# A change to a kernel

A Trainium2 kernel in raw Bass. Each change is traced through the code before it is run; then its result is given, and at the end why.

## The inputs

From the reference program:

~~~python
kernel_name = 'mk_metaformer_d1_conv_nchw128_r4_de9199'
_drawn_inputs = setup_inputs
def setup_inputs(seed: int=0):
    np.random.seed(seed)
    _w = jnp.asarray
    def _rec_inputs():
        import jax
        import jax.numpy as jnp
        _gk = jax.random.key(seed)
        x = -7.109e-05 + 0.9999 * jax.random.normal(jax.random.fold_in(_gk, 1), (8, 32, 64, 64), jnp.float32)
        return x
    x = _rec_inputs()
    def _L0_conv_setup():
        import jax, jax.numpy as jnp
        import numpy as np
        HEADS = 4
        DIM_HEAD = 32
        LN_EPS = 1e-05
        key = jax.random.key(seed)
        k1, k2, k3 = jax.random.split(key, 3)
        B, C, T, F = (8, 32, 64, 64)
        hidden = HEADS * DIM_HEAD
        x = jax.random.normal(k1, (B, C, T, F), dtype=jnp.float32)
        w_qkv = jax.random.normal(k2, (hidden * 3, C), dtype=jnp.float32) * (1.0 / np.sqrt(C))
        b_qkv = jnp.zeros((hidden * 3,), dtype=jnp.float32)
        w_out = jax.random.normal(k3, (C, hidden), dtype=jnp.float32) * (1.0 / np.sqrt(hidden))
        b_out = jnp.zeros((C,), dtype=jnp.float32)
        g_ln = jnp.ones((C,), dtype=jnp.float32)
        return {'x': x, 'w_qkv': w_qkv, 'b_qkv': b_qkv, 'w_out': w_out, 'b_out': b_out, 'g_ln': g_ln}
    _L0_conv_all = _L0_conv_setup()
    _L0_conv_in = {k: v for k, v in _L0_conv_all.items() if k in ('w_qkv', 'b_qkv', 'w_out', 'b_out', 'g_ln')}
    del _L0_conv_all
    def _L0_ffn_setup():
        import jax, jax.numpy as jnp
        import numpy as np
        B, N, D, C, E, K = (8, 2048, 32, 32, 8, 2)
        key = jax.random.key(seed)
        k0, k1, k2 = jax.random.split(key, 3)
        x = jax.random.normal(k0, (B, N, D), dtype=jnp.float32)
        router_w = jax.random.normal(k1, (D, E), dtype=jnp.float32) * 0.05
        router_b = jnp.zeros((E,), dtype=jnp.float32)
        expert_w = jax.random.normal(k2, (E, D, C), dtype=jnp.float32) * (1.0 / np.sqrt(D))
        expert_b = jnp.zeros((E, C), dtype=jnp.float32)
        return {'x': x, 'router_w': router_w, 'router_b': router_b, 'expert_w': expert_w, 'expert_b': expert_b}
    _L0_ffn_all = _L0_ffn_setup()
    _L0_ffn_in = {k: v for k, v in _L0_ffn_all.items() if k in ('router_w', 'router_b', 'expert_w', 'expert_b')}
    del _L0_ffn_all
    return {'x': x, 'L0_conv_w_qkv': _L0_conv_in['w_qkv'], 'L0_conv_b_qkv': _L0_conv_in['b_qkv'], 'L0_conv_w_out': _L0_conv_in['w_out'], 'L0_conv_b_out': _L0_conv_in['b_out'], 'L0_conv_g_ln': _L0_conv_in['g_ln'], 'L0_ffn_router_w': _L0_ffn_in['router_w'], 'L0_ffn_router_b': _L0_ffn_in['router_b'], 'L0_ffn_expert_w': _L0_ffn_in['expert_w'], 'L0_ffn_expert_b': _L0_ffn_in['expert_b']}
def setup_inputs(seed=0):
    import zlib
    import numpy as np
    out = dict(_drawn_inputs(seed))
    spreads = {'L0_conv_b_qkv': (0.0, 2.0),
     'L0_conv_b_out': (0.0, 0.1),
     'L0_conv_g_ln': (1.0, 0.2),
     'L0_ffn_router_b': (0.0, 0.1),
     'L0_ffn_expert_b': (0.0, 0.1)}
    factors = {'L0_conv_w_qkv': 8.0, 'L0_conv_w_out': 8.0}
    for name, (base, spread) in spreads.items():
        noise = np.random.default_rng([zlib.crc32(name.encode()), seed]).standard_normal(out[name].shape)
        drawn = base * np.exp(spread * noise) if base else spread * noise
        out[name] = jnp.asarray(drawn.astype(out[name].dtype))
    for name, factor in factors.items():
        out[name] = (out[name] * factor).astype(out[name].dtype)
    return out
~~~

## The kernel

This version passes the check below. Parts that the changes do not touch are left out, as marked.

~~~python
import concourse.bass as bass
from concourse import mybir
from contextlib import ExitStack
NB, C, N = 8, 32, 4096
HEADS, DH = 4, 32
CH = HEADS * DH
P = 128
G = N // P
J = P // C
T = G // J
E = 8
EPS = 1e-5
EPS_IN = 1e-6
SCALE = DH ** -0.5
QMAX, NORM, KMAX, GATE = 4, 8, 4, 8
QEXP, XT, STACK, KEXP, OUTU = 8, 2, 4, 8, 2
LAST = 26
STEPS = range(LAST)
AT_QEXP, AT_ATTEND, AT_RSTD2, AT_MEAN3, AT_RSTD3, AT_SPLIT3 = 0, 2, 11, 15, 18, 22
AT_HEADS = (3, 5, 7, 9)
AT_STACK3, AT_ROUTER, AT_ROUTE, AT_GATES, AT_EXPERTS, AT_OUT = 0, 4, 5, 7, 7, 8
AT_RSTD1, AT_SPLIT1, AT_STACK1, AT_KMAX, AT_KROW, AT_QMAX, AT_QROWS = 2, 6, 8, 9, 13, 12, 16
AT_KEXP, AT_SUMS, AT_CONTEXT = 15, 17, 25
EKS = 4
SETUP_V = 34
def build(nc, x, w_qkv, b_qkv, w_out, b_out, g_ln, router_w, router_b, expert_w, expert_b, out):
    f32, f16, u32, i32 = mybir.dt.float32, mybir.dt.float16, mybir.dt.uint32, mybir.dt.int32
    ALU, ACT, AX = mybir.AluOpType, mybir.ActivationFunctionType, mybir.AxisListType
    x_v = x.rearrange("b c (j t) f -> b j c (t f)", j=J)
    out_v = out.rearrange("b c (j t) f -> b j c (t f)", j=J)
    ctx = ExitStack()
    with ctx:
        def sb(name, shape, dt=f32):
            return ctx.enter_context(nc.sbuf_tensor(name, shape, dt))
        def sem(name):
            return ctx.enter_context(nc.semaphore(name))
        ident = sb("ident", [P, P])
# ... lines 38 to 58 left out
        NW = 2 * CH + E * C + E
# ... lines 60 to 76 left out
        LN = (1, 2, 3)
# ... lines 78 to 87 left out
        xhat = sb("xhat", [P, G, C + 1])
# ... lines 89 to 95 left out
        ek = sb("ek", [P, EKS, 4, CH])
        gnat = sb("gnat", [P, P])
        grec = sb("grec", [P, 1])
        gtr = sb("gtr", [C + 1, P])
        mix = sb("mix", [P, P])
        mixz = sb("mixz", [P, P + HEADS])
        nqmax = sb("nqmax", [P, 2, 16 * HEADS])
        qmax_nat = sb("qmax_nat", [P, 2, 2, 16 * HEADS], f16)
        qmax_tr = sb("qmax_tr", [P, 2, P], f16)
        eq = sb("eq", [P, EKS, 4 * P])
        zrec = sb("zrec", [P, 2, 4, HEADS])
        heads = sb("heads", [P, G, CH])
        pairs = sb("pairs", [P, G, 2 * C])
        scaled = sb("scaled", [P, G * C])
        gained = sb("gained", [P, G * C])
        x2 = sb("x2", [P, G * C])
        logit = sb("logit", [P, G, E])
        logit2 = sb("logit2", [P, G, E])
        tie1 = sb("tie1", [P, G, E])
        tie2 = sb("tie2", [P, G, E])
        one1 = sb("one1", [P, G, E])
        one2 = sb("one2", [P, G, E])
        gates = sb("gates", [P, G, E])
        top1 = sb("top1", [P, G])
        top2 = sb("top2", [P, G])
        pick1 = sb("pick1", [P, G])
        pick2 = sb("pick2", [P, G])
        gap = sb("gap", [P, G])
        e2 = sb("e2", [P, G])
        den = sb("den", [P, G])
        g1 = sb("g1", [P, G])
        g2 = sb("g2", [P, G])
        gated = sb("gated", [P, 2, E, 4, C])
        y_out = sb("y_out", [P, N // J])
        wide = ctx.enter_context(nc.psum_tensor("wide", [P, 2, 1024], f32))
        narrow = ctx.enter_context(nc.psum_tensor("narrow", [P, 2, 512], f32))
        sums = ctx.enter_context(nc.psum_tensor("sums", [P, 512], f32))
        small = ctx.enter_context(nc.psum_tensor("small", [P, 512], f32))
        loaded = sem("weights_loaded")
        made = sem("constants_made")
        setup_v = sem("setup_vector_steps")
        setup_t = sem("setup_tensor_steps")
        x_loaded = sem("x_loaded")
        stored = sem("stored")
        wide_full, wide_free = sem("wide_full"), sem("wide_free")
        narrow_full, narrow_free = sem("narrow_full"), sem("narrow_free")
        small_full, small_free = sem("small_full"), sem("small_free")
        ctx_free = sem("ctx_free")
        mean_ready = {k: sem(f"mean_ready{k}") for k in (1, 3)}
        center_ready = {k: sem(f"center_ready{k}") for k in LN}
        square_ready = {k: sem(f"square_ready{k}") for k in LN}
        rstd_ready = {k: sem(f"rstd_ready{k}") for k in LN}
        xhat_ready = {k: sem(f"xhat_ready{k}") for k in LN}
        high_ready = {k: sem(f"high_ready{k}") for k in (1, 3)}
        parts_ready = {k: sem(f"parts_ready{k}") for k in (1, 3)}
        kmax_nat_ready = sem("kmax_nat_ready")
        ek_used = sem("ek_used")
        mixz_ready = sem("mixz_ready")
        qmax_nat_ready = sem("qmax_nat_ready")
        x2_ready = sem("x2_ready")
        gap_ready, e2_ready = sem("gap_ready"), sem("e2_ready")
        gated_used = sem("gated_used")
        out_full = sem("out_full")
        y_ready = sem("y_ready")
        y_free = sem("y_free")
        ln1_v, kq_v = sem("layernorm1_vector_steps"), sem("key_query_vector_steps")
        norm_v = sem("normalise_vector_steps")
        ln23_v, route_v = sem("layernorm23_vector_steps"), sem("route_vector_steps")
        heads_p, ln2_p = sem("heads_pool_steps"), sem("layernorm2_pool_steps")
        LN1_V, KQ_V, LN23_V, ROUTE_V = 12, 5, 23, 18
        class Chain:
            def __init__(self, eng, s, base):
                self.eng, self.s, self.base, self.n = eng, s, base, 0
            def inc(self, ins):
                ins.then_inc(self.s, 1)
                self.n += 1
                return self
            def wait(self):
                self.eng.wait_ge(self.s, self.base + self.n)
        class Places:
            def __init__(self, i, cur, prev, nxt):
                if isinstance(i, int):
                    a, b, c = min(i + 1, NB), max(min(i, NB), 0), max(i - 1, 0)
                    self.w, self.n, self.s = 8 * a + 8 * b + 8 * c, 14 * a + 8 * b + 4 * c, 5 * a + c
                else:
                    self.w, self.n, self.s = 24 * i, 26 * i + 10, 6 * i + 4
                w = n = s = 0
                self.qexp, self.norm, self.gate, self.kmax, self.qmax = {}, {}, {}, {}, {}
                self.kexp, self.stack = {}, {1: {}, 3: {}}
                if prev:
                    self.logit, s = s, s + 1
                if nxt:
                    self.ktr, self.qtr, self.gtr, self.mix = s, s + 1, s + 3, s + 4
                    self.xt, n = n, n + XT
                for step in STEPS:
                    for there, table, at, count in (
                            (prev, self.stack[3], AT_STACK3, STACK), (cur, self.qexp, AT_QEXP, QEXP),
                            (nxt, self.stack[1], AT_STACK1, STACK), (nxt, self.kexp, AT_KEXP, KEXP)):
                        if there and 0 <= step - at < count:
                            table[step - at], n = n, n + 1
                    for there, table, at, count in (
                            (cur, self.norm, AT_ATTEND, NORM), (prev, self.gate, AT_EXPERTS, GATE),
                            (nxt, self.kmax, AT_KMAX, KMAX), (nxt, self.qmax, AT_QMAX, QMAX)):
                        if there and 0 <= step - at < count:
                            table[step - at], w = w, w + 1
        def run(engine, iteration):
            iteration(-1, False, False, True)
            iteration(0, True, False, True)
            with engine.Fori(1, NB - 1) as i:
                iteration(i, True, True, True)
            iteration(NB - 1, True, True, False)
            iteration(NB, False, True, False)
        def wait_slot(eng, free, at, slots):
            if isinstance(at, int) and at < slots:
                return
            eng.wait_ge(free, at - slots + 1)
        block = ctx.enter_context(nc.Block())
        @block.sync
        def _(sp):
            def load(b):
                sp.dma_start(x_in[:, :], x_v[bass.ds(b, 1)].rearrange("b j c i -> (b j) c i")).then_inc(x_loaded, 16)
            load(0)
            sp.dma_start(w_nat[:, :, :], w_qkv.rearrange("(s p) c -> p s c", p=P)).then_inc(loaded, 16)
            sp.dma_start(b_nat[:, :], b_qkv.rearrange("(s p) -> p s", p=P),
                         allow_slow_non_contiguous=True).then_inc(loaded, 16)
            sp.dma_start(wo_nat[:, :], w_out).then_inc(loaded, 16)
            sp.dma_start(bout_rep[:, :], b_out.partition_broadcast(P)).then_inc(loaded, 16)
# ... lines 223 to 234 left out
            def store(b):
                sp.wait_ge(y_ready, OUTU * b + OUTU)
                sp.dma_start(out_v[bass.ds(b, 1)].rearrange("b j c i -> (b j) c i"), y_out[:, :]).then_inc(stored, 16)
                sp.wait_ge(stored, 16 * b + 16)
                sp.sem_inc(y_free, 1)
            def load_next(b):
                sp.wait_ge(mean_ready[1], b)
                load(b)
# ... lines 243 to 251 left out
        def _(pool):
# ... lines 253 to 256 left out
            nc.gpsimd.memset(kmax_nat[:], 0.0).then_inc(made, 1)
            nc.gpsimd.memset(gnat[:], 0.0).then_inc(made, 1)
            nc.gpsimd.memset(xhat[:, :, C:C + 1], 1.0).then_inc(made, 1)
            for k in (1, 3):
# ... lines 261 to 275 left out
            nc.gpsimd.affine_select(out=row_low[:], in_=ones[:, 0:1], pattern=[[0, 1]], compare_op=ALU.is_ge,
                                    fill=0.0, base=-64, channel_multiplier=1).then_inc(made, 1)
            pool.wait_ge(made, 15)
            nc.gpsimd.affine_select(out=headmask[:], in_=headmask[:], pattern=[[DH, HEADS], [0, C]],
                                    compare_op=ALU.is_ge, fill=0.0, base=DH - 1,
# ... lines 281 to 287 left out
            nc.gpsimd.affine_select(out=row_low[:], in_=row_low[:], pattern=[[0, 1]], compare_op=ALU.is_ge,
                                    fill=0.0, base=95, channel_multiplier=-1).then_inc(made, 1)
            pool.wait_ge(made, 19)
            nc.gpsimd.affine_select(out=row_low[:], in_=row_low[:], pattern=[[0, 1]], compare_op=ALU.not_equal,
                                    fill=1.0, base=-97, channel_multiplier=1).then_inc(made, 1)
            nc.gpsimd.iota(rank[:], pattern=[[0, G], [-1, E]], base=E, channel_multiplier=0,
                           allow_small_or_imprecise_dtypes=True).then_inc(made, 1)
            def per_tile(stat):
                return stat[:].unsqueeze(2).broadcast_to([P, G, C])
            def tiles(flat):
                return flat.rearrange("p (g c) -> p g c", c=C)
            def center(k, src, b):
                pool.wait_ge(mean_ready[k], b + 1)
                nc.gpsimd.tensor_tensor(tiles(centered[k][:]), tiles(src), per_tile(nmean[k]),
                                        ALU.add).then_inc(center_ready[k], 1)
            def scale(k, dst, b):
                pool.wait_ge(rstd_ready[k], b + 1)
                return nc.gpsimd.tensor_tensor(dst, tiles(centered[k][:]), per_tile(rstd[k]), ALU.mult)
            def sum_heads(pos, c, f, q):
                pool.wait_ge(wide_free, pos.w + pos.norm[2 * q + 1] + 1)
                here = slice(8 * q, 8 * q + 8)
                c.inc(nc.gpsimd.tensor_tensor(pairs[:, here, :], heads[:, here, 0:2 * C], heads[:, here, 2 * C:4 * C],
                                              ALU.add))
                c.wait()
                c.inc(nc.gpsimd.tensor_tensor(tiles(centered[2][:])[:, here, :], pairs[:, here, 0:C],
                                              pairs[:, here, C:2 * C], ALU.add))
                c.wait()
                nc.gpsimd.tensor_tensor(tiles(gained[:])[:, here, :], tiles(centered[2][:])[:, here, :],
                                        g_rep[:].unsqueeze(1).broadcast_to([P, 8, C]),
                                        ALU.mult).then_inc(center_ready[2], 1)
            def iteration(i, cur, prev, nxt):
                f, g, n, pos = i, i - 1, i + 1, Places(i, cur, prev, nxt)
                ch, c2 = Chain(pool, heads_p, 8 * f), Chain(pool, ln2_p, f)
                for step in STEPS:
                    if nxt and step == 0:
                        center(1, x_tok[:, n % 2, :], n)
                    if nxt and step == AT_RSTD1:
                        if cur:
                            pool.wait_ge(ek_used, KEXP * f + KEXP)
                        scale(1, xhat[:, :, 0:C], n).then_inc(xhat_ready[1], 1)
                    if cur and step in AT_HEADS:
                        sum_heads(pos, ch, f, AT_HEADS.index(step))
                if cur:
                    pool.wait_ge(rstd_ready[2], f + 1)
                    c2.inc(nc.gpsimd.tensor_tensor(tiles(scaled[:]), tiles(gained[:]), per_tile(rstd[2]), ALU.mult))
                    c2.wait()
                    if prev:
                        pool.wait_ge(out_full, OUTU * g + OUTU)
                    nc.gpsimd.tensor_tensor(x2[:], scaled[:], x_tok[:, f % 2, :], ALU.add).then_inc(x2_ready, 1)
                    pool.wait_ge(x2_ready, f + 1)
                    center(3, x2[:], f)
                    scale(3, xhat3[:], f).then_inc(xhat_ready[3], 1)
            run(pool, iteration)
        @block.scalar
        def _(act):
            act.wait_ge(setup_v, SETUP_V)
            def square(k, b):
                act.wait_ge(center_ready[k], 4 * b + 4 if k == 2 else b + 1)
                nc.scalar.activation(squares[k][:], centered[k][:], ACT.Square).then_inc(square_ready[k], 1)
            def copy_stack(k, pos, u):
                act.wait_ge(narrow_full, pos.n + pos.stack[k][u] + 1)
                nc.scalar.copy(stack[k][:, 1024 * u:1024 * u + 1024],
                               narrow[:, pos.stack[k][u] % 2, :].bitcast(f16)).then_inc(narrow_free, 1)
            def high_parts(k, b, src):
                act.wait_ge(xhat_ready[k], b + 1)
                nc.scalar.copy(parts[k][:, :, 0:C], src).then_inc(high_ready[k], 1)
                nc.scalar.copy(parts[k][:, :, 2 * C:3 * C], src).then_inc(parts_ready[k], 1)
            def key_exp(pos, n, u):
                act.wait_ge(narrow_full, pos.n + pos.kexp[u] + 1)
                if not (isinstance(n, int) and KEXP * n + u < EKS):
                    act.wait_ge(ek_used, KEXP * n + u - EKS + 1)
                nc.scalar.activation(ek[:, u % EKS, :, :].rearrange("p a b -> p (a b)"),
                                     narrow[:, pos.kexp[u] % 2, :], ACT.Exp,
                                     scale=wscale[:, 0:1]).then_inc(narrow_free, 1)
            def query_exp(pos, u):
                act.wait_ge(narrow_full, pos.n + pos.qexp[u] + 1)
                if u >= EKS:
                    act.wait_ge(wide_full, pos.w + pos.norm[u - EKS] + 1)
                nc.scalar.activation(eq[:, u % EKS, :], narrow[:, pos.qexp[u] % 2, :], ACT.Exp,
                                     scale=wscale[:, 0:1]).then_inc(narrow_free, 1)
            def copy_output(g, u):
                act.wait_ge(out_full, OUTU * g + u + 1)
                if u == 0:
                    act.wait_ge(y_free, g + 1)
                nc.scalar.copy(y_out[:, 512 * u:512 * u + 512], sums[:, :]).then_inc(y_ready, 1)
            def iteration(i, cur, prev, nxt):
                f, g, n, pos = i, i - 1, i + 1, Places(i, cur, prev, nxt)
                if nxt:
                    for u in range(XT):
                        act.wait_ge(narrow_full, pos.n + pos.xt + u + 1)
                        nc.scalar.copy(x_tok[:, n % 2, 512 * u:512 * u + 512],
                                       narrow[:, (pos.xt + u) % 2, :]).then_inc(narrow_free, 1)
                for step in STEPS:
                    if prev and 0 <= step - AT_STACK3 < STACK:
                        copy_stack(3, pos, step - AT_STACK3)
                    if cur and 0 <= step - AT_QEXP < QEXP:
                        query_exp(pos, step - AT_QEXP)
                    if nxt and step == AT_RSTD1 - 1:
                        square(1, n)
                    if prev and step == AT_ROUTER:
                        act.wait_ge(small_full, pos.s + pos.logit + 1)
                        nc.scalar.copy(logit[:].rearrange("p g e -> p (g e)"), small[:, 0:G * E]).then_inc(small_free, 1)
                    if prev and step == AT_GATES:
                        act.wait_ge(gap_ready, g + 1)
                        nc.scalar.activation(e2[:], gap[:], ACT.Exp, scale=wscale[:, 2:3]).then_inc(e2_ready, 1)
                    if nxt and step == AT_SPLIT1:
                        high_parts(1, n, xhat[:, :, 0:C])
                    if nxt and 0 <= step - AT_STACK1 < STACK:
                        copy_stack(1, pos, step - AT_STACK1)
                    if cur and step == AT_RSTD2 - 1:
                        square(2, f)
                    if cur and step == AT_RSTD3:
                        square(3, f)
                    if nxt and 0 <= step - AT_KEXP < KEXP:
                        key_exp(pos, n, step - AT_KEXP)
                    if prev and step in (AT_OUT + 3, AT_OUT + 7):
                        copy_output(g, (step - AT_OUT) // 4)
                    if cur and step == AT_SPLIT3:
                        high_parts(3, f, xhat3[:])
            run(act, iteration)
        @block.vector
        def _(dve):
            st = Chain(dve, setup_v, 0)
            dve.wait_ge(loaded, 16 * 15)
            dve.wait_ge(made, 21)
            for r in range(3):
                st.inc(nc.vector.tensor_copy(qk_nat[:, :, C * r:C * r + C], w_nat[:, 0:2, :]))
# ... lines 415 to 428 left out
            st.inc(nc.vector.tensor_copy(mixz[:, P:P + HEADS], headmask[:, :, 0]))
            dve.wait_ge(setup_t, 1)
            st.inc(nc.vector.tensor_copy(w_rows[:, 0:2 * CH], wide[:, 0, 0:2 * CH]))
            st.inc(nc.vector.tensor_tensor(wo_block[:], headmask[:],
# ... lines 433 to 435 left out
            for n, (lo, hi) in enumerate(groups):
                st.inc(nc.vector.tensor_reduce(amax[:, n:n + 1], w_rows[:, lo:hi], AX.X, ALU.max,
                                               apply_absolute_value=True))
            dve.wait_ge(setup_t, 2)
            st.inc(nc.vector.tensor_reduce(gmax[:], wide[0:3, 1, 0:P], AX.X, ALU.max))
            u_psum = wide[0:C + 1, 1, 512:512 + P].rearrange("p (h o) -> p h o", h=HEADS)
# ... lines 442 to 452 left out
            st.inc(nc.vector.tensor_scalar(gdiag[:], ident[0:3, 0:3], gpow[:], None, ALU.mult))
            dve.wait_ge(setup_t, 3)
            st.inc(nc.vector.tensor_copy(wscale[:], wide[:, 0, 0:3]))
            st.wait()
# ... lines 457 to 470 left out
            def tiles(flat):
                return flat.rearrange("p (g c) -> p g c", c=C)
            def over_experts(stat):
                return stat[:].unsqueeze(2).broadcast_to([P, G, E])
            def mean(k, c, src):
                c.inc(nc.vector.tensor_reduce(nsum[k][:], tiles(src), AX.X, ALU.add, negate=True))
                c.wait()
                nc.vector.tensor_scalar(nmean[k][:], nsum[k][:], 1.0 / C, None, ALU.mult).then_inc(mean_ready[k], 1)
            def inverse_root(k, c, b, eps):
                dve.wait_ge(square_ready[k], b + 1)
                c.inc(nc.vector.tensor_reduce(vsum[k][:], tiles(squares[k][:]), AX.X, ALU.add))
                c.wait()
# ... lines 483 to 495 left out
                nc.vector.scalar_tensor_tensor(rstd[k][:], ru[k][:], 1.5, root[k][:], ALU.add,
                                               ALU.mult).then_inc(rstd_ready[k], 1)
            def low_part(k, b, src):
                dve.wait_ge(high_ready[k], b + 1)
                nc.vector.tensor_tensor(parts[k][:, :, C:2 * C], src, parts[k][:, :, 0:C],
                                        ALU.subtract).then_inc(parts_ready[k], 1)
            def query_max(pos, c, u):
                half = u // 2
                dve.wait_ge(wide_full, pos.w + pos.qmax[u] + 1)
                nc.vector.tensor_reduce(nqmax[:, half, 32 * (u % 2):32 * (u % 2) + 32],
                                        wide[:, pos.qmax[u] % 2, :].rearrange("p (a d) -> p a d", d=DH),
                                        AX.X, ALU.max, negate=True).then_inc(wide_free, 1)
                if u % 2:
                    dve.wait_ge(wide_free, pos.w + pos.qmax[u] + 1)
                    c.inc(nc.vector.tensor_copy(qmax_nat[:, half, 0, :], nqmax[:, half, :]))
                    c.wait()
                    nc.vector.tensor_tensor(qmax_nat[:, half, 1, :], nqmax[:, half, :], qmax_nat[:, half, 0, :],
                                            ALU.subtract).then_inc(qmax_nat_ready, 1)
            def copy_query_max(pos):
                for half in range(2):
                    dve.wait_ge(small_full, pos.s + pos.qtr + half + 1)
                    nc.vector.tensor_copy(qmax_tr[:, half, :],
                                          small[:, 0:P // 2].bitcast(f16)).then_inc(small_free, 1)
            def normalise(pos, c, u):
                dve.wait_ge(wide_full, pos.w + pos.norm[u] + 1)
                src = wide[:, pos.norm[u] % 2, :].rearrange("p (t c) -> p t c", t=4)
                c.inc(nc.vector.reciprocal(zrec[:, u % 2, :, :], src[:, :, P:P + HEADS]))
                c.wait()
                nc.vector.tensor_tensor(
                    heads[:, 4 * u:4 * u + 4, :].rearrange("p t (h c) -> p t h c", h=HEADS),
                    src[:, :, 0:P].rearrange("p t (h c) -> p t h c", h=HEADS),
                    zrec[:, u % 2, :, :].unsqueeze(3).broadcast_to([P, 4, HEADS, C]),
                    ALU.mult).then_inc(wide_free, 1)
            def key_max(pos, u):
                dve.wait_ge(wide_full, pos.w + pos.kmax[u] + 1)
                nc.vector.tensor_reduce(kmax[:, u:u + 1], wide[:, pos.kmax[u] % 2, :], AX.X,
                                        ALU.max).then_inc(wide_free, 1)
            def key_max_parts(pos, c):
                dve.wait_ge(wide_free, pos.w + pos.kmax[KMAX - 1] + 1)
                c.inc(nc.vector.tensor_reduce(nkmax[:], kmax[:], AX.X, ALU.max, negate=True))
                c.wait()
                c.inc(nc.vector.tensor_copy(kmax_nat[:, 98:99], nkmax[:]))
                c.wait()
                nc.vector.tensor_tensor(kmax_nat[:, 99:100], nkmax[:], kmax_nat[:, 98:99],
                                        ALU.subtract).then_inc(kmax_nat_ready, 1)
            def weights_with_key_max(pos):
                dve.wait_ge(small_full, pos.s + pos.ktr + 1)
                nc.vector.tensor_tensor(ws_kmax[:], ws_k, small[:, 0:P // 2].bitcast(f16),
                                        ALU.add).then_inc(small_free, 1)
            def context(pos, c, f):
                dve.wait_ge(ek_used, KEXP * f + KEXP)
                c.inc(nc.vector.reciprocal(grec[:], sums[:, C:C + 1]))
                c.wait()
                nc.vector.tensor_scalar(gnat[:, 0:C + 1], sums[:, 0:C + 1], grec[:], None, ALU.mult).then_inc(ctx_free, 1)
                dve.wait_ge(small_full, pos.s + pos.gtr + 1)
                nc.vector.tensor_copy(gtr[:], small[0:C + 1, 0:P]).then_inc(small_free, 1)
                dve.wait_ge(small_full, pos.s + pos.mix + 1)
                nc.vector.tensor_tensor(mix[:], small[:, 0:P], ctxscale[:].rearrange("p h c -> p (h c)"),
                                        ALU.mult).then_inc(small_free, 1)
                dve.wait_ge(small_free, pos.s + pos.mix + 1)
                nc.vector.tensor_tensor(mixz[:, 0:P], mix[:], ctxbias[:].rearrange("p h c -> p (h c)"),
                                        ALU.add).then_inc(mixz_ready, 1)
            def route(pos, c, half):
                def step(ins):
                    c.inc(ins)
                    c.wait()
                if half:
# ... lines 563 to 566 left out
                    return
                dve.wait_ge(small_free, pos.s + pos.logit + 1)
                step(nc.vector.tensor_reduce(top1[:], logit[:], AX.X, ALU.max))
                step(nc.vector.tensor_tensor(tie1[:], logit[:], over_experts(top1), ALU.is_equal))
# ... lines 571 to 578 left out
            def make_gates(c, h):
                def step(ins):
                    c.inc(ins)
                    c.wait()
                dve.wait_ge(e2_ready, h + 1)
                step(nc.vector.tensor_scalar(den[:], e2[:], 1.0, None, ALU.add))
                step(nc.vector.reciprocal(g1[:], den[:]))
                step(nc.vector.tensor_scalar(g1[:], g1[:], wscale[:, 1:2], None, ALU.mult))
                step(nc.vector.tensor_tensor(g2[:], g1[:], e2[:], ALU.mult))
                step(nc.vector.tensor_tensor(one1[:], one1[:], over_experts(g1), ALU.mult))
                step(nc.vector.tensor_tensor(one2[:], one2[:], over_experts(g2), ALU.mult))
                step(nc.vector.tensor_tensor(gates[:], one1[:], one2[:], ALU.add))
            def gate(pos, g, u):
                dve.wait_ge(wide_full, pos.w + pos.gate[u] + 1)
                if u >= 2:
                    dve.wait_ge(gated_used, GATE * g + u - 1)
                nc.vector.tensor_tensor(
                    gated[:, u % 2, :, :, :].rearrange("p e t c -> p t e c"),
                    wide[:, pos.gate[u] % 2, :].rearrange("p (t e c) -> p t e c", t=4, e=E),
                    gates[:, 4 * u:4 * u + 4, :].unsqueeze(3).broadcast_to([P, 4, E, C]),
                    ALU.mult).then_inc(wide_free, 1)
            def iteration(i, cur, prev, nxt):
                f, g, n, pos = i, i - 1, i + 1, Places(i, cur, prev, nxt)
                c1, ckq, cn = Chain(dve, ln1_v, LN1_V * n), Chain(dve, kq_v, KQ_V * n), Chain(dve, norm_v, NORM * f)
                c23, cr = Chain(dve, ln23_v, LN23_V * f), Chain(dve, route_v, ROUTE_V * g)
                if nxt:
                    dve.wait_ge(narrow_free, pos.n + pos.xt + XT)
                    mean(1, c1, x_tok[:, n % 2, :])
                for step in STEPS:
                    if cur and 0 <= step - AT_ATTEND < NORM:
                        normalise(pos, cn, step - AT_ATTEND)
                    if nxt and step == AT_RSTD1:
                        inverse_root(1, c1, n, EPS_IN)
                    if prev and step in (AT_ROUTE, AT_ROUTE + 1):
                        route(pos, cr, step - AT_ROUTE)
                    if prev and step == AT_GATES:
                        make_gates(cr, g)
                    if nxt and step == AT_SPLIT1:
                        low_part(1, n, xhat[:, :, 0:C])
                    if prev and 0 <= step - AT_EXPERTS < GATE:
                        gate(pos, g, step - AT_EXPERTS)
                    if nxt and 0 <= step - AT_KMAX < KMAX:
                        key_max(pos, step - AT_KMAX)
                    if nxt and step == AT_KROW:
                        key_max_parts(pos, ckq)
                    if nxt and 0 <= step - AT_QMAX < QMAX:
                        query_max(pos, ckq, step - AT_QMAX)
                    if nxt and step == AT_KROW + 1:
                        weights_with_key_max(pos)
                    if cur and step == AT_RSTD2:
                        inverse_root(2, c23, f, EPS)
                    if cur and step == AT_MEAN3:
                        dve.wait_ge(x2_ready, f + 1)
                        mean(3, c23, x2[:])
                    if nxt and step == AT_QROWS:
                        copy_query_max(pos)
                    if cur and step == AT_RSTD3:
                        inverse_root(3, c23, f, EPS)
                    if cur and step == AT_SPLIT3:
                        low_part(3, f, xhat3[:])
                    if nxt and step == AT_CONTEXT:
                        context(pos, ckq, n)
                assert not nxt or (c1.n, ckq.n) == (LN1_V, KQ_V), (c1.n, ckq.n)
                assert not cur or c23.n == LN23_V, c23.n
                assert not prev or cr.n == ROUTE_V, cr.n
            run(dve, iteration)
        @block.tensor
        def _(pe):
            def mm(dst, lhs, rhs, start=True, stop=True):
                return nc.tensor.matmul(dst, lhs, rhs, start=start, stop=stop)
            def tr(dst, src, idt, start=True, stop=True):
                return nc.tensor.matmul(dst, src, idt, is_transpose=True, start=start, stop=stop)
            pe.wait_ge(made, 11)
            pe.wait_ge(setup_v, 7)
            for s in range(2):
                tr(wide[:, 0, P * s:P * s + P], qk_nat[:, s, :], ident[:])
            tr(wide[:, 0, 256:256 + C], wo_nat[:, :], ident[0:C, 0:C]).then_inc(setup_t, 1)
            pe.wait_ge(setup_v, 18)
            tr(wide[0:3, 1, 0:P], amax[:, :], ident[:])
            mm(wide[0:C + 1, 1, 512:512 + P], v_nat[:, :],
               wo_block[:].rearrange("p h c -> p (h c)")).then_inc(setup_t, 1)
            pe.wait_ge(setup_v, 25)
            mm(wide[:, 0, 0:3], ones[0:3, :], gdiag[:, :]).then_inc(setup_t, 1)
            pe.wait_ge(setup_v, SETUP_V)
            def to_tokens(pos, f):
                pe.wait_ge(x_loaded, 16 * f + 16)
                for u in range(XT):
                    wait_slot(pe, narrow_free, pos.n + pos.xt + u, 2)
                    for t in range(4):
                        ins = tr(narrow[:, (pos.xt + u) % 2, P * t:P * t + P],
                                 x_in[:, 512 * u + P * t:512 * u + P * t + P], ident[:])
                    ins.then_inc(narrow_full, 1)
            def query_logits_by_token(pos, u):
                wait_slot(pe, wide_free, pos.w + pos.qmax[u], 2)
                for t in range(8):
                    tile = P * (8 * u + t)
                    ins = mm(wide[:, pos.qmax[u] % 2, P * t:P * t + P], stack[1][:, tile:tile + P], ws_q)
                ins.then_inc(wide_full, 1)
            def query_max_rows(pos, g):
                for half in range(2):
                    pe.wait_ge(qmax_nat_ready, 2 * g + half + 1)
                    wait_slot(pe, small_free, pos.s + pos.qtr + half, 1)
                    tr(small[:, 0:P // 2].bitcast(f16),
                       qmax_nat[:, half, :, :].rearrange("p a b -> p (a b)"), ident16[:]).then_inc(small_full, 1)
            def attend(pos, u):
                pe.wait_ge(narrow_free, pos.n + pos.qexp[u] + 1)
                wait_slot(pe, wide_free, pos.w + pos.norm[u], 2)
                for t in range(4):
                    ins = mm(wide[:, pos.norm[u] % 2, 256 * t:256 * t + P + HEADS],
                             eq[:, u % EKS, P * t:P * t + P], mixz[:, :])
                ins.then_inc(wide_full, 1)
            def query_logits(pos, u):
                half = u // 4
                wait_slot(pe, narrow_free, pos.n + pos.qexp[u], 2)
                slot = pos.qexp[u] % 2
                mm(narrow[:, slot, :], ws_q, stack[1][:, 512 * u:512 * u + 512], stop=False)
                for t in range(4):
                    ins = mm(narrow[:, slot, P * t:P * t + P], maxpick[:, 4 * (u % 4) + t, :],
                             qmax_tr[:, half, :], start=False, stop=(t == 3))
                ins.then_inc(narrow_full, 1)
            def make_stack(k, pos, b, u):
                if u == 0:
                    pe.wait_ge(parts_ready[k], 2 * b + 2)
                wait_slot(pe, narrow_free, pos.n + pos.stack[k][u], 2)
                for t in range(8):
                    ins = tr(narrow[:, pos.stack[k][u] % 2, P // 2 * t:P // 2 * t + P // 2].bitcast(f16),
                             parts[k][:, 8 * u + t, :], ident16[:])
                ins.then_inc(narrow_full, 1)
            def key_logits_by_channel(pos, u):
                pe.wait_ge(narrow_free, pos.n + pos.stack[1][u] + 1)
                wait_slot(pe, wide_free, pos.w + pos.kmax[u], 2)
                for h in range(2):
                    at = 1024 * u + 512 * h
                    ins = mm(wide[:, pos.kmax[u] % 2, 512 * h:512 * h + 512], ws_k, stack[1][:, at:at + 512])
                ins.then_inc(wide_full, 1)
            def key_logits_by_token(pos, u):
                if u == 0:
                    pe.wait_ge(small_free, pos.s + pos.ktr + 1)
                wait_slot(pe, narrow_free, pos.n + pos.kexp[u], 2)
                for t in range(4):
                    tile = P * (4 * u + t)
                    ins = mm(narrow[:, pos.kexp[u] % 2, P * t:P * t + P], stack[1][:, tile:tile + P], ws_kmax[:])
                ins.then_inc(narrow_full, 1)
            def sum_context(pos, u):
                pe.wait_ge(narrow_free, pos.n + pos.kexp[u] + 1)
                for t in range(4):
                    ins = mm(sums[:, 0:C + 1], ek[:, u % EKS, t, :], xhat[:, 4 * u + t, :],
                             start=(u == 0 and t == 0), stop=(u == KEXP - 1 and t == 3))
                ins.then_inc(ek_used, 1)
            def key_max_row(pos, f):
                pe.wait_ge(kmax_nat_ready, f + 1)
                wait_slot(pe, small_free, pos.s + pos.ktr, 1)
                tr(small[:, 0:P // 2].bitcast(f16), kmax_nat[:, :], ident16[:]).then_inc(small_full, 1)
            def mix_context(pos, n):
                pe.wait_ge(ctx_free, n + 1)
                wait_slot(pe, small_free, pos.s + pos.gtr, 1)
                tr(small[:, 0:P], gnat[:, :], ident[:]).then_inc(small_full, 1)
                pe.wait_ge(small_free, pos.s + pos.gtr + 1)
                mm(small[:, 0:P], gtr[:, :], u_mat[:, :]).then_inc(small_full, 1)
            def router(pos):
                pe.wait_ge(narrow_free, pos.n + pos.stack[3][STACK - 1] + 1)
                wait_slot(pe, small_free, pos.s + pos.logit, 1)
                for t in range(G):
                    ins = mm(small[:, E * t:E * t + E], stack[3][:, P * t:P * t + P], ws_r)
                ins.then_inc(small_full, 1)
            def experts(pos, u):
                wait_slot(pe, wide_free, pos.w + pos.gate[u], 2)
                for t in range(4):
                    tile = P * (4 * u + t)
                    ins = mm(wide[:, pos.gate[u] % 2, 256 * t:256 * t + 256], stack[3][:, tile:tile + P], ws_e)
                ins.then_inc(wide_full, 1)
            def add_experts(pos, g, v):
                pe.wait_ge(wide_free, pos.w + pos.gate[v] + 1)
                if v % 4 == 0:
                    if not (isinstance(g, int) and g == 0 and v == 0):
                        pe.wait_ge(y_ready, OUTU * g + v // 4)
                dst = sums[:, P * (v % 4):P * (v % 4) + P]
                for e in range(E):
                    ins = tr(dst, gated[:, v % 2, e, :, :].rearrange("p t c -> p (t c)"), ident[:], start=(e == 0), stop=False)
                ins.then_inc(gated_used, 1)
                ins = tr(dst, x2[:, P * v:P * v + P], ident[:], start=False, stop=True)
                if v % 4 == 3:
                    ins.then_inc(out_full, 1)
            def iteration(i, cur, prev, nxt):
                f, g, n, pos = i, i - 1, i + 1, Places(i, cur, prev, nxt)
                if nxt:
                    to_tokens(pos, n)
                for step in STEPS:
                    if prev and 0 <= step - AT_STACK3 < STACK:
                        make_stack(3, pos, g, step - AT_STACK3)
                    if cur and 0 <= step - AT_QEXP < QEXP:
                        query_logits(pos, step - AT_QEXP)
                    if nxt and 0 <= step - AT_STACK1 < STACK:
                        make_stack(1, pos, n, step - AT_STACK1)
                    if prev and step == AT_ROUTER:
                        router(pos)
                    if nxt and 0 <= step - AT_KEXP < KEXP:
                        key_logits_by_token(pos, step - AT_KEXP)
                    if cur and 0 <= step - AT_ATTEND < NORM:
                        if step == AT_ATTEND:
                            pe.wait_ge(mixz_ready, f + 1)
                        attend(pos, step - AT_ATTEND)
                    if prev and 0 <= step - AT_EXPERTS < GATE:
                        experts(pos, step - AT_EXPERTS)
                    if nxt and 0 <= step - AT_KMAX < KMAX:
                        key_logits_by_channel(pos, step - AT_KMAX)
                    if nxt and step == AT_KROW:
                        key_max_row(pos, n)
                    if nxt and 0 <= step - AT_QMAX < QMAX:
                        query_logits_by_token(pos, step - AT_QMAX)
                    if prev and 0 <= step - AT_OUT < GATE:
                        add_experts(pos, g, step - AT_OUT)
                    if nxt and step == AT_QROWS:
                        query_max_rows(pos, n)
                    if nxt and 0 <= step - AT_SUMS < KEXP:
                        if prev and step == AT_SUMS:
                            pe.wait_ge(y_ready, OUTU * g + OUTU)
                        sum_context(pos, step - AT_SUMS)
                    if nxt and step == AT_CONTEXT:
                        mix_context(pos, n)
            run(pe, iteration)
_INS = ['x', 'L0_conv_w_qkv', 'L0_conv_b_qkv', 'L0_conv_w_out', 'L0_conv_b_out', 'L0_conv_g_ln',
        'L0_ffn_router_w', 'L0_ffn_router_b', 'L0_ffn_expert_w', 'L0_ffn_expert_b']
def kernel(**inputs):
    import numpy as _np
    import concourse.bacc as _bacc
    from concourse import mybir as _mybir
    from concourse.bass_utils import run_bass_kernel_spmd as _run
    nc = _bacc.Bacc("TRN2", target_bir_lowering=False, num_devices=1)
    arrays, args = {}, []
    for name in _INS:
        a = _np.ascontiguousarray(inputs[name])
        arrays[f"in_{name}_dram"] = a
        args.append(nc.dram_tensor(f"in_{name}_dram", a.shape, _mybir.dt.from_np(a.dtype), kind="ExternalInput").ap())
    out = nc.dram_tensor("out_dram", (8, 32, 64, 64), _mybir.dt.float32, kind="ExternalOutput").ap()
# ... lines 814 to 817 left out
~~~

## The check

Each version is built for the chip and then run in the instruction-level simulator with its race detector on. The run must end, and the outputs must be finite and agree with the reference within bounds. A version can fail by a data race, a semaphore race, a deadlock, NaN or inf, wrong values, a read of memory that it has not written, or a refusal by the build. The simulator fills memory that was never written with NaN and refuses most reads of bytes that still belong to an earlier tile.

## Change 1, to the kernel above

~~~diff
--- before.py
+++ after.py
@@ -19,6 +19,7 @@
 AT_QEXP, AT_ATTEND, AT_RSTD2, AT_MEAN3, AT_RSTD3, AT_SPLIT3 = 0, 2, 11, 15, 18, 22
 AT_HEADS = (3, 5, 7, 9)
 AT_STACK3, AT_ROUTER, AT_ROUTE, AT_GATES, AT_EXPERTS, AT_OUT = 0, 4, 5, 7, 7, 8
+AT_RESIDUAL = 5
 AT_RSTD1, AT_SPLIT1, AT_STACK1, AT_KMAX, AT_KROW, AT_QMAX, AT_QROWS = 2, 6, 8, 9, 13, 12, 16
 AT_KEXP, AT_SUMS, AT_CONTEXT = 15, 17, 25
 EKS = 4
@@ -109,6 +110,7 @@
         scaled = sb("scaled", [P, G * C])
         gained = sb("gained", [P, G * C])
         x2 = sb("x2", [P, G * C])
+        residual = sb("residual", [P, G * C])
         logit = sb("logit", [P, G, E])
         logit2 = sb("logit2", [P, G, E])
         tie1 = sb("tie1", [P, G, E])
@@ -140,7 +142,6 @@
         wide_full, wide_free = sem("wide_full"), sem("wide_free")
         narrow_full, narrow_free = sem("narrow_full"), sem("narrow_free")
         small_full, small_free = sem("small_full"), sem("small_free")
-        ctx_free = sem("ctx_free")
         mean_ready = {k: sem(f"mean_ready{k}") for k in (1, 3)}
         center_ready = {k: sem(f"center_ready{k}") for k in LN}
         square_ready = {k: sem(f"square_ready{k}") for k in LN}
@@ -153,6 +154,7 @@
         mixz_ready = sem("mixz_ready")
         qmax_nat_ready = sem("qmax_nat_ready")
         x2_ready = sem("x2_ready")
+        residual_ready = sem("residual_ready")
         gap_ready, e2_ready = sem("gap_ready"), sem("e2_ready")
         gated_used = sem("gated_used")
         out_full = sem("out_full")
@@ -176,16 +178,16 @@
             def __init__(self, i, cur, prev, nxt):
                 if isinstance(i, int):
                     a, b, c = min(i + 1, NB), max(min(i, NB), 0), max(i - 1, 0)
-                    self.w, self.n, self.s = 8 * a + 8 * b + 8 * c, 14 * a + 8 * b + 4 * c, 5 * a + c
+                    self.w, self.n, self.s = 8 * a + 8 * b + 8 * c, 14 * a + 8 * b + 4 * c, 6 * a + c
                 else:
-                    self.w, self.n, self.s = 24 * i, 26 * i + 10, 6 * i + 4
+                    self.w, self.n, self.s = 24 * i, 26 * i + 10, 7 * i + 5
                 w = n = s = 0
                 self.qexp, self.norm, self.gate, self.kmax, self.qmax = {}, {}, {}, {}, {}
                 self.kexp, self.stack = {}, {1: {}, 3: {}}
                 if prev:
                     self.logit, s = s, s + 1
                 if nxt:
-                    self.ktr, self.qtr, self.gtr, self.mix = s, s + 1, s + 3, s + 4
+                    self.ktr, self.qtr, self.ctx, self.gtr, self.mix = s, s + 1, s + 3, s + 4, s + 5
                     self.xt, n = n, n + XT
                 for step in STEPS:
                     for there, table, at, count in (
@@ -332,7 +334,7 @@
                     c2.inc(nc.gpsimd.tensor_tensor(tiles(scaled[:]), tiles(gained[:]), per_tile(rstd[2]), ALU.mult))
                     c2.wait()
                     if prev:
-                        pool.wait_ge(out_full, OUTU * g + OUTU)
+                        pool.wait_ge(residual_ready, g + 1)
                     nc.gpsimd.tensor_tensor(x2[:], scaled[:], x_tok[:, f % 2, :], ALU.add).then_inc(x2_ready, 1)
                     pool.wait_ge(x2_ready, f + 1)
                     center(3, x2[:], f)
@@ -387,6 +389,11 @@
                     if prev and step == AT_ROUTER:
                         act.wait_ge(small_full, pos.s + pos.logit + 1)
                         nc.scalar.copy(logit[:].rearrange("p g e -> p (g e)"), small[:, 0:G * E]).then_inc(small_free, 1)
+                    if prev and step == AT_RESIDUAL:
+                        act.wait_ge(x2_ready, g + 1)
+                        if not (isinstance(g, int) and g == 0):
+                            act.wait_ge(out_full, OUTU * g)
+                        nc.scalar.copy(residual[:], x2[:]).then_inc(residual_ready, 1)
                     if prev and step == AT_GATES:
                         act.wait_ge(gap_ready, g + 1)
                         nc.scalar.activation(e2[:], gap[:], ACT.Exp, scale=wscale[:, 2:3]).then_inc(e2_ready, 1)
@@ -543,10 +550,11 @@
                 nc.vector.tensor_tensor(ws_kmax[:], ws_k, small[:, 0:P // 2].bitcast(f16),
                                         ALU.add).then_inc(small_free, 1)
             def context(pos, c, f):
-                dve.wait_ge(ek_used, KEXP * f + KEXP)
-                c.inc(nc.vector.reciprocal(grec[:], sums[:, C:C + 1]))
-                c.wait()
-                nc.vector.tensor_scalar(gnat[:, 0:C + 1], sums[:, 0:C + 1], grec[:], None, ALU.mult).then_inc(ctx_free, 1)
+                dve.wait_ge(small_full, pos.s + pos.ctx + 1)
+                c.inc(nc.vector.reciprocal(grec[:], small[:, C:C + 1]))
+                c.wait()
+                nc.vector.tensor_scalar(gnat[:, 0:C + 1], small[:, 0:C + 1], grec[:], None,
+                                        ALU.mult).then_inc(small_free, 1)
                 dve.wait_ge(small_full, pos.s + pos.gtr + 1)
                 nc.vector.tensor_copy(gtr[:], small[0:C + 1, 0:P]).then_inc(small_free, 1)
                 dve.wait_ge(small_full, pos.s + pos.mix + 1)
@@ -719,18 +727,22 @@
                     tile = P * (4 * u + t)
                     ins = mm(narrow[:, pos.kexp[u] % 2, P * t:P * t + P], stack[1][:, tile:tile + P], ws_kmax[:])
                 ins.then_inc(narrow_full, 1)
-            def sum_context(pos, u):
+            def sum_context(pos, n, u):
                 pe.wait_ge(narrow_free, pos.n + pos.kexp[u] + 1)
+                if u == 0:
+                    wait_slot(pe, small_free, pos.s + pos.ctx, 1)
                 for t in range(4):
-                    ins = mm(sums[:, 0:C + 1], ek[:, u % EKS, t, :], xhat[:, 4 * u + t, :],
+                    ins = mm(small[:, 0:C + 1], ek[:, u % EKS, t, :], xhat[:, 4 * u + t, :],
                              start=(u == 0 and t == 0), stop=(u == KEXP - 1 and t == 3))
                 ins.then_inc(ek_used, 1)
+                if u == KEXP - 1:
+                    pe.wait_ge(ek_used, KEXP * n + KEXP)
+                    pe.sem_inc(small_full, 1)
             def key_max_row(pos, f):
                 pe.wait_ge(kmax_nat_ready, f + 1)
                 wait_slot(pe, small_free, pos.s + pos.ktr, 1)
                 tr(small[:, 0:P // 2].bitcast(f16), kmax_nat[:, :], ident16[:]).then_inc(small_full, 1)
             def mix_context(pos, n):
-                pe.wait_ge(ctx_free, n + 1)
                 wait_slot(pe, small_free, pos.s + pos.gtr, 1)
                 tr(small[:, 0:P], gnat[:, :], ident[:]).then_inc(small_full, 1)
                 pe.wait_ge(small_free, pos.s + pos.gtr + 1)
@@ -749,6 +761,8 @@
                 ins.then_inc(wide_full, 1)
             def add_experts(pos, g, v):
                 pe.wait_ge(wide_free, pos.w + pos.gate[v] + 1)
+                if v == 0:
+                    pe.wait_ge(residual_ready, g + 1)
                 if v % 4 == 0:
                     if not (isinstance(g, int) and g == 0 and v == 0):
                         pe.wait_ge(y_ready, OUTU * g + v // 4)
@@ -756,7 +770,7 @@
                 for e in range(E):
                     ins = tr(dst, gated[:, v % 2, e, :, :].rearrange("p t c -> p (t c)"), ident[:], start=(e == 0), stop=False)
                 ins.then_inc(gated_used, 1)
-                ins = tr(dst, x2[:, P * v:P * v + P], ident[:], start=False, stop=True)
+                ins = tr(dst, residual[:, P * v:P * v + P], ident[:], start=False, stop=True)
                 if v % 4 == 3:
                     ins.then_inc(out_full, 1)
             def iteration(i, cur, prev, nxt):
@@ -791,9 +805,7 @@
                     if nxt and step == AT_QROWS:
                         query_max_rows(pos, n)
                     if nxt and 0 <= step - AT_SUMS < KEXP:
-                        if prev and step == AT_SUMS:
-                            pe.wait_ge(y_ready, OUTU * g + OUTU)
-                        sum_context(pos, step - AT_SUMS)
+                        sum_context(pos, n, step - AT_SUMS)
                     if nxt and step == AT_CONTEXT:
                         mix_context(pos, n)
             run(pe, iteration)
~~~

### Trace

1. Hunks in diff order.
   - New constant `AT_RESIDUAL = 5`; new SBUF tile `residual` [P, 1024] f32.
   - `ctx_free` removed; `residual_ready` added.
   - `Places`: `small` uses go from 5 to 6 per nxt; new index `self.ctx` between qtr and gtr.
   - Pool: the wait before writing `x2` changes from `out_full` to `residual_ready`.
   - ACT: at step 5, copy `x2` to `residual`, with two waits.
   - DVE `context`: reads `small` instead of `sums`, waits on `small_full`, frees with `small_free`.
   - PE `sum_context`: accumulates in `small[:, 0:33]`, waits for the slot at u=0, does `sem_inc(small_full)` after u=7.
   - PE `mix_context`: `ctx_free` wait gone.
   - PE `add_experts`: waits on `residual_ready` at v=0 and transposes `residual`.
   - PE: the `y_ready` wait before `sum_context` is gone.

2. Space. `residual` adds 4096 bytes per partition. Printed tiles come to about 81 KiB (`heads` 16 KiB; `ek`, `eq`, `pairs` and `gated` 8 KiB each). Unprinted ones whose shapes show in their uses (x_in, x_tok, centered, squares, parts, stack, maxpick, xhat3) add roughly 75 to 90 KiB. Near 170 of about 208 KiB, so there is room. The semaphore count is unchanged.

3. `small` numbering. Does the base match the uses issued? Iteration -1: a=0, s=0; ktr 0, qtr 1 and 2, ctx 3, gtr 4, mix 5: six uses. Iteration 0: a=1, c=0, base 6, ends at 12. Loop i=1: 7+5=12, with logit 0, ktr 1, qtr 2 and 3, ctx 4, gtr 5, mix 6: seven uses. i=6 has base 47 and ends at 54. Iteration 7: a=8, c=6, 48+6=54, one use. Iteration 8: 48+7=55. Bases agree everywhere.

   PE order is router at step 4, `key_max_row` 13, `query_max_rows` 16, `sum_context` 17 to 24, `mix_context` 25, which matches the index order.

4. Increments for the new use. `sum_context` puts no `small_full` on a matmul; its last one has `ins.then_inc(ek_used, 1)`. Then come `pe.wait_ge(ek_used, KEXP * n + KEXP)` and `pe.sem_inc(small_full, 1)`. A bare sequencer increment would fire before the matmul finished, as the Trainium skill's PSUM page warns of a trailing nop. Here the wait precedes it: n=0 needs 8, which is exactly eight increments from u=0..7; n=1 needs 16. Only PE increments `ek_used`, so reaching 8 means the last matmul has completed.

   Can the increment mix with others on `small_full`? At u=0 PE waits `small_free >= pos.s + pos.ctx` (3 in the first trip), so both qtr fills were already consumed. The next increment, from `tr(small[:, 0:P], gnat...)`, waits `small_free >= 4`, which needs the DVE to have consumed ctx. Each value therefore has one possible producer. On the free side, DVE gives one increment from `tensor_scalar` for ctx, then gtr and mix: six frees in trip one.

5. Removed `ctx_free`. PE reads `gnat` in `mix_context` after `wait_slot(pe, small_free, pos.s + pos.gtr, 1)`, i.e. `small_free >= pos.s + pos.gtr`. The increment that reaches it sits on the `tensor_scalar` that writes `gnat`. Same ordering by another name. The DVE's dropped `ek_used` wait is carried by `small_full`, whose increment follows that wait.

6. The accumulation group in `small`. Does another matmul with start land in the bank while the group is open? The group runs from step 17 (`u == 0 and t == 0` starts) to step 24. Router, `key_max_row` and `query_max_rows` fall at 4, 13 and 16, and `mix_context` at 25. None lies between. The first matmul covers all 128 partitions, so earlier bits from transposes are cleared.

   Bank collisions: the last readers before u=0 are the DVE's qtr copies, whose `small_free` is awaited. The reciprocal and `tensor_scalar` begin after the final matmul, and PE stays away until the free. ACT's logit copy was freed before ktr. The operands are one PSUM tensor plus an SBUF [P,1] scalar, legal on the DVE. `c` still gains one increment, so ckq is 2+2+1 = 5.

7. `sums` after its `y_ready` wait left. Its only writer is now `add_experts`, its only reader `copy_output`. v=0 of group g waits `y_ready >= 2g`, v=4 waits `2g+1`. For g=0 there is no earlier reader; in the loop g is symbolic and the wait is for 0. The second copy of group g is thus awaited by v=0 of group g+1. Did the removed wait protect other things? Later PE writes to `narrow`, `wide` and `small` each have their own free wait, so nothing hung on it.

8. `residual` writes and reads. ACT waits `x2_ready >= g+1`; at i=1, g=0 that is 1, from Pool's tail in iteration 0. It then waits `out_full >= 2g`: at i=2, 2, i.e. group 0's v=7 transpose done, and PE finishes matmuls in order. So rewriting `residual` is ordered after PE's reads of the previous group. PE at v=0 waits `residual_ready >= g+1` before its first read; v=1..7 follow in program order. At iteration 8, g=7: ACT waits 8 and 14, PE waits 8; both are reached.

9. `x2` overwrites. Pool in iteration f writes `x2` after `residual_ready >= g+1 = f`, so ACT's copy of the older `x2` is complete. The other reader, the DVE's `mean(3)`, finished before `mean_ready[3]`, which Pool's `center(3)` awaited an iteration earlier. Pool's own read in `center` precedes `rstd_ready[3]`, which reaches it through ACT's square. PE no longer reads `x2`.

   Did the old `out_full` wait also guard `x_tok`? ACT rewrites slot f%2 in iteration f+1, after `high_parts(3, f)` awaited `xhat_ready[3]`, which Pool issues past its `x2` step. That chain does not involve `out_full`.

10. Deadlock. ACT step 5 needs PE steps up to 5: `query_exp(5)` needs `query_logits(5)` and attend(1) at step 3. Its `x2_ready` was already implied by `high_parts(3)` at step 22 of the previous iteration, and its `out_full` by `copy_output`. PE first needs `residual_ready` at step 8, ahead of nothing ACT requires by step 5. Pool's tail now waits on ACT step 5 instead of PE step 15, an earlier event.

    The new wait at PE step 17 needs the DVE's step 16. Before that the DVE waits at step 15 on `x2_ready`, from Pool, which needs `rstd_ready[2]` (DVE 11, ACT square at 10) and ACT step 5. Nothing there needs PE beyond 16. PE's step 16 already waited on the DVE's first qtr copy. ACT's `key_exp(4)` waits for `sum_context(0)`, which follows from the same acyclic chain. `inverse_root` and `route` are partly left out, but no changed name is seen to enter them.

11. Values. An fp32 `scalar.copy` carries `x2` into `residual`, and the transpose index `P * v` is the same. The context sum has the same operands in another bank. Results should match the earlier version.

12. Weighing. No fault was met. The riskiest access is the DVE's read of `small` behind a sequencer `sem_inc`; `pe.wait_ge(ek_used, KEXP * n + KEXP)` closes it. Next is the reuse of `residual`, closed by `act.wait_ge(out_full, OUTU * g)`. The forecast is that the version passes; the remaining doubt lies in the unprinted lines and in how the detector treats a sequencer increment on a semaphore that matmuls also raise.

Verdict before the run: it passes the check (chance of passing: 90 in 100).

### Result

The version passed the check.

## Why change 1 passed

A near version failed with a data race:

~~~text
PsumBankConflict: PSUM bank conflict (core 0): DVE READ(small) and the earlier PE WRITE(small) both use PSUM bank 7, partitions 0-31, and nothing orders them: the earlier instruction is PE instruction #111 and engine DVE is only synchronized with PE instructions through #97.
Prior Instruction I-1826 :  PE Matmult out=[dt.float32@small_set+384:[[512, 128], [1, 33]]] in=[dt.float32@xhat_set+165:[[1056, 128], [1, 33]], dt.float32@ek_set+640:[[2048, 128], [1, 128]]] start_tensor_calc=False stop_tensor_calc=False tile_size=(128, 128) tile_position=(0, 0) 
[cut]
~~~

From that version to this one (the hunks that bear on the fault; 3 others are left out):

~~~diff
--- before.py
+++ after.py
@@ -133,7 +133,5 @@
         narrow = ctx.enter_context(nc.psum_tensor("narrow", [P, 2, 512], f32))
         sums = ctx.enter_context(nc.psum_tensor("sums", [P, 512], f32))
-        small_bank = ctx.enter_context(nc.psum_tensor("small", [P, 512], f32))
-        small = small_bank[:, 0:G * E]
-        ctx_sums = small_bank[:, 384:384 + C + 1]
+        small = ctx.enter_context(nc.psum_tensor("small", [P, 512], f32))
         loaded = sem("weights_loaded")
         made = sem("constants_made")
@@ -182,7 +179,7 @@
                 if isinstance(i, int):
                     a, b, c = min(i + 1, NB), max(min(i, NB), 0), max(i - 1, 0)
-                    self.w, self.n, self.s = 8 * a + 8 * b + 8 * c, 14 * a + 8 * b + 4 * c, 5 * a + c
+                    self.w, self.n, self.s = 8 * a + 8 * b + 8 * c, 14 * a + 8 * b + 4 * c, 6 * a + c
                 else:
-                    self.w, self.n, self.s = 24 * i, 26 * i + 10, 6 * i + 4
+                    self.w, self.n, self.s = 24 * i, 26 * i + 10, 7 * i + 5
                 w = n = s = 0
                 self.qexp, self.norm, self.gate, self.kmax, self.qmax = {}, {}, {}, {}, {}
@@ -191,5 +188,5 @@
                     self.logit, s = s, s + 1
                 if nxt:
-                    self.ktr, self.qtr, self.gtr, self.mix = s, s + 1, s + 3, s + 4
+                    self.ktr, self.qtr, self.ctx, self.gtr, self.mix = s, s + 1, s + 3, s + 4, s + 5
                     self.xt, n = n, n + XT
                 for step in STEPS:
@@ -554,8 +551,9 @@
                                         ALU.add).then_inc(small_free, 1)
             def context(pos, c, f):
-                dve.wait_ge(ek_used, KEXP * f + KEXP)
-                c.inc(nc.vector.reciprocal(grec[:], ctx_sums[:, C:C + 1]))
-                c.wait()
-                nc.vector.tensor_scalar(gnat[:, 0:C + 1], ctx_sums[:, :], grec[:], None, ALU.mult).then_inc(ctx_free, 1)
+                dve.wait_ge(small_full, pos.s + pos.ctx + 1)
+                c.inc(nc.vector.reciprocal(grec[:], small[:, C:C + 1]))
+                c.wait()
+                nc.vector.tensor_scalar(gnat[:, 0:C + 1], small[:, 0:C + 1], grec[:], None,
+                                        ALU.mult).then_inc(small_free, 1)
                 dve.wait_ge(small_full, pos.s + pos.gtr + 1)
                 nc.vector.tensor_copy(gtr[:], small[0:C + 1, 0:P]).then_inc(small_free, 1)
@@ -730,10 +728,15 @@
                     ins = mm(narrow[:, pos.kexp[u] % 2, P * t:P * t + P], stack[1][:, tile:tile + P], ws_kmax[:])
                 ins.then_inc(narrow_full, 1)
-            def sum_context(pos, u):
+            def sum_context(pos, n, u):
                 pe.wait_ge(narrow_free, pos.n + pos.kexp[u] + 1)
+                if u == 0:
+                    wait_slot(pe, small_free, pos.s + pos.ctx, 1)
                 for t in range(4):
-                    ins = mm(ctx_sums[:, :], ek[:, u % EKS, t, :], xhat[:, 4 * u + t, :],
+                    ins = mm(small[:, 0:C + 1], ek[:, u % EKS, t, :], xhat[:, 4 * u + t, :],
                              start=(u == 0 and t == 0), stop=(u == KEXP - 1 and t == 3))
                 ins.then_inc(ek_used, 1)
+                if u == KEXP - 1:
+                    pe.wait_ge(ek_used, KEXP * n + KEXP)
+                    pe.sem_inc(small_full, 1)
             def key_max_row(pos, f):
                 pe.wait_ge(kmax_nat_ready, f + 1)
~~~

The place most easily broken is PSUM bank 7, now shared by the transposes read by the DVE and the context sums. After `query_max_rows` issues the half-1 transpose, PE goes on to `sum_context`, while the DVE may still be in `copy_query_max`. What holds it is `wait_slot(pe, small_free, pos.s + pos.ctx, 1)` at u=0: in the first trip it waits for 3, meaning ktr and both qtr uses have been read.

The near version put `ctx_sums` at column 384 of the same bank and had no such wait. Its message names PE #111, whose operands `xhat_set+165` (5·33) and `ek_set+640` (5·128) are tile 5: u=1, t=1. Counting PE matmuls from one, #97 is the half-1 transpose, and the next fourteen (4+4+4+2) reach #111. The DVE reader is therefore likely the half-1 copy; the message does not name its instruction.

The rule, from the message and the Trainium skill's PSUM page: accesses by two engines to one bank × quadrant must be ordered, even at disjoint columns. In the other direction, `pe.wait_ge(ek_used, KEXP * n + KEXP)` before `sem_inc` keeps the DVE's read of the sums behind the last matmul. Numbering six uses (seven with prev) keeps these waits aligned.

The trace in hindsight. The forecast was right. Step 6 decided it: the last readers before u=0 are the DVE's qtr copies, and `small_free` is awaited, which is exactly the order the near version lacked. Step 4 closes the opposite direction and step 3 the numbering; the bases 6, 12, 47, 54 and 55 recount correctly. 

The doubt about how the detector treats the sequencer's `sem_inc` beside matmul increments is settled for the simulator by the pass. Behaviour on a chip was not run. The space estimate in step 2 rested partly on left-out tiles, and step 10 on the left-out parts of `inverse_root` and `route`.

To carry over. When an accumulation moves into a PSUM bank that other engines read, check that its first matmul waits for the last reader of that bank. Disjoint columns do not replace that wait.
